# A change to a kernel

A Trainium2 kernel in raw Bass. Each change is traced through the code before it is run; then its result is given, and at the end why.

## The inputs

From the reference program:

~~~python
kernel_name = 'mk_adaln_d2_jaxref_r8_1da97c'
~~~

The reference program's inputs, by name, type and shape:

~~~text
L0_attn_x: float32 [8, 256, 128]
L0_attn_Wq: float32 [128, 128]
L0_attn_bq: float32 [128]
L0_attn_Wk: float32 [128, 128]
L0_attn_bk: float32 [128]
L0_attn_Wv: float32 [128, 128]
L0_attn_bv: float32 [128]
L0_attn_Wo: float32 [128, 128]
L0_attn_bo: float32 [128]
L0_ffn_router_w: float32 [16, 128]
L0_ffn_gate_up_proj: float32 [16, 128, 256]
L0_ffn_down_proj: float32 [16, 128, 128]
L0_ffn_shared_gate_w: float32 [512, 128]
L0_ffn_shared_up_w: float32 [512, 128]
L0_ffn_shared_down_w: float32 [128, 512]
L0_c: float32 [8, 128]
L0_wmod: float32 [128, 768]
L1_attn_W_Q: float32 [128, 128]
L1_attn_W_K: float32 [128, 128]
L1_attn_W_V: float32 [128, 128]
L1_attn_W_O: float32 [128, 128]
L1_ffn_w_gate: float32 [352, 128]
L1_ffn_w_up: float32 [352, 128]
L1_ffn_w_down: float32 [128, 352]
L1_c: float32 [8, 128]
L1_wmod: float32 [128, 768]
~~~

## The kernel

This version passes the check below. Parts that the changes do not touch are left out, as marked.

~~~python
from contextlib import ExitStack
import concourse.bass as bass
from concourse import mybir
ALU = mybir.AluOpType
ACT = mybir.ActivationFunctionType
AX_X = mybir.AxisListType.X
F32 = mybir.dt.float32
BF16 = mybir.dt.bfloat16
I32 = mybir.dt.int32
U32 = mybir.dt.uint32
ds = bass.ds
P = 128
NB, SEQ = 8, 256
TPB = SEQ // P
NT = NB * TPB
# ... lines 16 to 29 left out
E, F = 16, 128
SF = 512
# ... lines 32 to 37 left out
QB = 16
# ... lines 39 to 44 left out
def build(nc, x_in, ct_in, wmod_in, wattn0_in, bcol_in, brow_in, wattn1_in, router_in, wsh_in, wshd_in,
          wgu_in, wdn_in, ffn_up_in, ffn_down_in, out):
    with ExitStack() as ctx:
        def sb(name, shape, dt=F32):
            return ctx.enter_context(nc.sbuf_tensor(name, shape, dt))
        def sem(name):
            return ctx.enter_context(nc.semaphore(name))
# ... lines 52 to 63 left out
        ident = sb("ident", [P, P])
# ... lines 65 to 69 left out
        weights = sb("weights", [P, 16 + 2 * SF + SF + E * 3 * F])
        w_router = weights[:, 0:E]
        w_sh = weights[:, 16:16 + 2 * SF].rearrange("p (a f) -> p a f", a=2)
        w_shd = weights[:, 1040:1040 + SF].rearrange("p (f e) -> p f e", f=FT)
        w_gu = weights[:, 1552:1552 + 2 * E * F].rearrange("p (n f) -> p n f", n=E)
        w_dn = weights[:, 5648:5648 + E * F].rearrange("p (n e) -> p n e", n=E)
        zeros = sb("zeros", [P, 512])
        arena = sb("arena", [P, ARENA])
# ... lines 78 to 80 left out
            def take(self, n, dt=F32):
                words = n if dt in (F32, I32, U32) else (n + 1) // 2
                a = arena[:, self.at:self.at + words]
                self.at += words
                assert self.at <= ARENA, self.at
                return a if dt == F32 else a.bitcast(dt)
        ps = ctx.enter_context(nc.psum_tensor("ps", [P, 8, 512], F32))
        ps_nat = [ps[:, i, :] for i in (0, 1)]
        ps_t = [ps[:, 2:4, :].rearrange("p a n -> p (a n)"),
                ps[:, 4:6, :].rearrange("p a n -> p (a n)")]
        ps_pv, ps_m = ps[:, 6, :], ps[:, 7, :]
# ... lines 92 to 96 left out
        part = [[r.take(NPART * 512, BF16).rearrange("p (i t) -> p i t", i=NPART) for _ in range(2)]
                for _ in range(2)]
        full = [[r.take(512) for _ in range(2)] for _ in range(2)]
        rest = [[r.take(512) for _ in range(2)] for _ in range(2)]
        STACKS_AT = r.at
        stack_q = [r.take(H * SEQ, BF16).rearrange("p (h t) -> p h t", h=H) for _ in range(2)]
        stack_k = [r.take(H * SEQ, BF16).rearrange("p (h t) -> p h t", h=H) for _ in range(2)]
        STACKS_END = r.at
        v_nat = r.take(NT * P).rearrange("p (t e) -> p t e", t=NT)
        v_aug = [r.take(TPB * H * 32).rearrange("p (k h c) -> p k h c", k=TPB, h=H) for _ in range(2)]
        prob = [r.take(1024) for _ in range(2)]
        o_sb = [r.take(512) for _ in range(2)]
# ... lines 109 to 111 left out
        mx = [r.take(TPB * HH).rearrange("p (t h) -> p t h", t=TPB) for _ in range(2)]
        mx_hl = [r.take(TPB * 2 * HH, BF16).rearrange("p (t a h) -> p t a h", t=TPB, a=2) for _ in range(2)]
        mx_T = [r.take(TPB * P, BF16) for _ in range(2)]
# ... lines 115 to 125 left out
        q_max, q_scale, q_inv = (r.take(6 * P // QB) for _ in range(3))
# ... lines 127 to 129 left out
        shT = [r.take(512) for _ in range(FT)]
        sh_silu = [r.take(512) for _ in range(2)]
        et = lambda dt=F32: r.take(E * NT, dt).rearrange("p (e t) -> p e t", e=E)
        logit, is_top, tie, rank_in, total, upto, slot_of, picked = (et() for _ in range(8))
# ... lines 134 to 140 left out
        top, low, score, pos = (r.take(NT) for _ in range(4))
        part_tiles, tiles, end, start, start_slot = (r.take(E) for _ in range(5))
# ... lines 143 to 149 left out
        slot_in = [r.take(GT * P).rearrange("p (t e) -> p t e", t=GT) for _ in range(4)]
        slot_T, ex_silu, ex_act, ex_T = ([r.take(GT * P).rearrange("p (t e) -> p t e", t=GT) for _ in range(2)]
                                         for _ in range(4))
# ... lines 153 to 160 left out
        b_max, b_den = ([r.take(32) for _ in range(2)] for _ in range(2))
        qT = weights[:, 0:TOK]
        r.at = 0
        b_prob, b_pT = ([r.take(1024) for _ in range(2)] for _ in range(2))
        b_o, b_oT, b_y = ([r.take(TPB * P) for _ in range(2)] for _ in range(3))
        assert r.at <= STACKS_AT
        made = {}
        def sems(prefix, names="", **start):
            named = made.setdefault(prefix, {n: sem(f"{prefix}_{n}") for n in names.split()})
# ... lines 170 to 181 left out
        def act_mod_silu(act):
            act.wait_ge(s_in["ct"], 16)
            act.activation(sc[:], ct[:], ACT.Silu).then_inc(s_silu, 1)
# ... lines 185 to 190 left out
        def dve_mod_columns(dve, L):
# ... lines 192 to 198 left out
            dve.scalar_tensor_tensor(t1, g, -1.0, g, ALU.mult, ALU.max).then_inc(m["col_read"], 1)
            dve.tensor_scalar(t2, g, 0.0, 2.0, ALU.is_ge, ALU.mult).then_inc(m["col_read"], 1)
# ... lines 201 to 203 left out
            dve.scalar_tensor_tensor(g, t2, 1.0, t1, ALU.subtract, ALU.mult).then_inc(m["col_done"], 1)
        def pe_mod(pe, L):
# ... lines 206 to 208 left out
            for b in range(NB):
                if b >= 2:
                    pe.wait_ge(m["bc_read"], b - 1)
                for n, kind in enumerate((GA, SB, CB)):
                    mm = pe.matmul(ps_nat[b % 2][:, n * P:(n + 1) * P], modc[:, L, kind, b:b + 1].to_broadcast([P, P]),
                                   ident[:], start=True, stop=True)
                mm.then_inc(m["bc_mm"], 1)
        def pe_mod_kind(pe, L, kind, done):
            m = mod[L]
            for g in range(2):
                if done:
                    pe.wait_ge(m["bc_read"], done - 1 + g)
                for b in range(4):
                    mm = pe.matmul(ps_nat[g][:, b * P:(b + 1) * P],
                                   modc[:, L, kind, 4 * g + b:4 * g + b + 1].to_broadcast([P, P]), ident[:],
# ... lines 224 to 245 left out
        def dve_ln_fold(dve, s):
# ... lines 247 to 250 left out
            dve.tensor_tensor(diff, mean_e, mean_o, ALU.subtract).then_inc(s["fold"], 1)
            dve.tensor_tensor(varsum, var_e, var_o, ALU.add).then_inc(s["fold"], 1)
            dve.wait_ge(s["fold"], s["fold0"] + 3)
            dve.tensor_scalar(mean, mean2, 0.5, None, ALU.mult).then_inc(s["fold"], 1)
            dve.tensor_tensor(sq, diff, diff, ALU.mult).then_inc(s["fold"], 1)
            dve.wait_ge(s["fold"], s["fold0"] + 5)
            dve.tensor_scalar(quarter, sq, 0.25, EPS, ALU.mult, ALU.add).then_inc(s["fold"], 1)
            dve.wait_ge(s["fold"], s["fold0"] + 6)
            dve.scalar_tensor_tensor(var, varsum, 1.0 / P, quarter, ALU.mult, ALU.add).then_inc(s["fold"], 1)
# ... lines 260 to 263 left out
        def dve_ln_apply(dve, s):
            dve.wait_ge(s["root"], s["root0"] + 1)
            with dve.Fori(0, NB // 4) as i:
                for c in range(4):
                    b, p = 4 * i + c, c % 2
                    dve.wait_ge(s["xn_free"], s["xn_free0"] + b + 1)
                    for k in range(TPB):
                        t = TPB * b + k
                        dve.tensor_scalar(xn[:, p, k, :], x[:, ds(t, 1), :].rearrange("p a e -> p (a e)"),
                                          lnt[:, 1, ds(t, 1)], lnt[:, 7, ds(t, 1)],
                                          ALU.subtract, ALU.mult).then_inc(s["xn"], 1)
        def pe_ln_transpose(pe, s, L):
# ... lines 276 to 278 left out
            with pe.Fori(0, NB // 4) as i:
                for c in range(4):
# ... lines 281 to 283 left out
                    for k in range(TPB):
                        tr = pe.transpose(ps_nat[p][:, k * P:(k + 1) * P], xn[:, p, k, :], ident[:])
# ... lines 286 to 323 left out
        def dve_split(dve, s, i):
            for turn in range(2):
                n = 4 * i + 2 * turn
                for side in range(2):
                    dve.wait_ge(s["part0"], s["part00"] + n + side + 1)
                    dve.tensor_tensor(rest[side][turn], full[side][turn], part[side][turn][:, 0, :],
                                      ALU.subtract).then_inc(s["rest1"], 1)
                for side in range(2):
                    dve.wait_ge(s["rest1"], s["rest10"] + n + side + 1)
                    dve.wait_ge(s["part1"], s["part10"] + n + side + 1)
                    dve.tensor_tensor(part[side][turn][:, 2, :], rest[side][turn],
                                      part[side][turn][:, 1, :], ALU.subtract).then_inc(s["full_free"], 1)
# ... lines 336 to 477 left out
        def pe_o_T(pe, a, b, hf):
# ... lines 479 to 481 left out
            for qt in range(TPB):
                for jj in range(2):
                    mm = pe.transpose(ps_m[:, (2 * qt + jj) * P:(2 * qt + jj + 1) * P],
                                      o_sb[hf][:, jj * SEQ + qt * P:jj * SEQ + (qt + 1) * P], ident[:])
            mm.then_inc(s["misc_mm"], 1)
        def pe_on_T(pe, a, b):
            s = a.s
            pe.wait_ge(s["misc_read"], s["misc_read0"] + a.misc(b, "on"))
            for qt in range(TPB):
                mm = pe.transpose(ps_m[:, qt * P:(qt + 1) * P], o_nat[:, qt, :], ident[:])
# ... lines 492 to 542 left out
        def dve_max(dve, a, b, n):
# ... lines 544 to 553 left out
            dve.tensor_reduce(mx[hf][:, qt, w * g:w * (g + 1)], ps_nat[n % 2].rearrange("p (h k) -> p h k", h=w),
                              AX_X, ALU.max).then_inc(s["nat_read"], 1)
        def dve_max_cut(dve, a, b, hf):
# ... lines 557 to 562 left out
            dve.tensor_tensor(mx_hl[hf][:, :, 1, :], mx[hf], mx_hl[hf][:, :, 0, :], ALU.subtract)\
# ... lines 564 to 571 left out
        def dve_normalise(dve, a, b, hf):
# ... lines 573 to 583 left out
            dve.tensor_tensor(o_nat[:, :, hf * 64:hf * 64 + 64].rearrange("p t (g c) -> p t g c", c=DH),
                              m[:, :, :, 0:DH], dn.unsqueeze(3).to_broadcast([P, TPB, 8, DH]),
                              ALU.mult).then_inc(s["misc_read"], 1)
        def dve_gate(dve, a, b):
# ... lines 588 to 592 left out
            dve.tensor_tensor(y_att, ps_m[:, 0:TPB * P].rearrange("p (t e) -> p t e", t=TPB), g,
                              ALU.mult).then_inc(s["misc_read"], 1)
# ... lines 595 to 692 left out
        def pool_output_bias(pool):
# ... lines 694 to 696 left out
            pool.tensor_tensor(h[:, 0:NB, :], bc[:, :, 0, :], brow[:, 1, :].unsqueeze(1).to_broadcast([P, NB, P]),
                               op=ALU.mult).then_inc(s_bo, 1)
# ... lines 699 to 790 left out
        def sp_attention(sp, a):
            s = a.s
            sp_iteration(sp, a, 0, 0)
            if a.L == 0:
                sp.dma_start(w_gu, wgu_in).then_inc(moe["weights"], 16)
# ... lines 796 to 799 left out
            if a.L == 0:
                sp.dma_start(w_dn, wdn_in).then_inc(moe["weights"], 16)
# ... lines 802 to 808 left out
        moe = sems("moe", "zero zeroed weights consts h_ready hT_bank hT logit_mm router onehot count_mm "
                   "pos expert score scaled scattered up_mm up_read sh_silu sh_act down_mm sh_out "
                   "tA_mm slot_T gu_mm silu act tB_mm ex_T y_mm y added")
# ... lines 812 to 814 left out
        def dve_ln_half(dve, s, ready, i):
            nb = LN_UNROLL // TPB
            for j in range(LN_UNROLL):
                t = LN_UNROLL * i + j
                dve.tensor_scalar(h[:, ds(t, 1), :].rearrange("p a e -> p (a e)"),
                                  x[:, ds(t, 1), :].rearrange("p a e -> p (a e)"),
                                  lnt[:, 1, ds(t, 1)], lnt[:, 7, ds(t, 1)], ALU.subtract, ALU.mult).then_inc(s["xn"], 1)
# ... lines 822 to 824 left out
            dve.tensor_tensor(hb, hb, spread(2), ALU.mult).then_inc(s["xn"], 1)
            dve.wait_ge(s["xn"], s["xn0"] + (LN_UNROLL + 1) * i + LN_UNROLL + 1)
            dve.tensor_tensor(hb, hb, spread(1), ALU.add).then_inc(ready, 1)
        def pe_h_transpose(pe, part_):
            for t in range(LN_UNROLL * part_, LN_UNROLL * (part_ + 1)):
# ... lines 830 to 833 left out
                tr = pe.transpose(ps_nat[t // 4 % 2][:, t % 4 * P:(t % 4 + 1) * P], h[:, t, :], ident[:])
# ... lines 835 to 861 left out
        def dve_pick(dve):
# ... lines 863 to 866 left out
            dve.tensor_reduce(top, te(logit), AX_X, ALU.max).then_inc(m["router"], 1)
# ... lines 868 to 872 left out
            dve.tensor_tensor(tie, is_top, weight, ALU.mult).then_inc(m["router"], 1)
            dve.wait_ge(m["router"], 4)
            dve.tensor_reduce(low, te(tie), AX_X, ALU.max).then_inc(m["router"], 1)
# ... lines 876 to 887 left out
        def dve_scale(dve):
            m = moe
            dve.wait_ge(m["score"], 1)
            dve.tensor_tensor(h_scaled, h[:], score.unsqueeze(2).to_broadcast([P, NT, P]), ALU.mult).then_inc(m["scaled"], 1)
        def dve_slots(dve):
# ... lines 893 to 901 left out
            step(dve.tensor_tensor_scan(upto.rearrange("p e t -> p (e t)"), not_first.rearrange("p e t -> p (e t)"),
                                        total.rearrange("p e t -> p (e t)"), 0.0, ALU.mult, ALU.add))
            step(dve.tensor_scalar(part_tiles, upto[:, :, NT - 1], 1.0 / P, (P - 1.0) / P - 0.5 + 0.5 / P,
                                   ALU.mult, ALU.add))
            step(dve.tensor_scalar(tiles, part_tiles, MAGIC, MAGIC, ALU.add, ALU.subtract))
            step(dve.tensor_tensor_scan(end, ones_e, tiles, 0.0, ALU.mult, ALU.add))
            step(dve.tensor_tensor(start, end, tiles, ALU.subtract))
            step(dve.tensor_scalar(start_slot, start, float(P), None, ALU.mult))
            step(dve.tensor_tensor(rank_in, v(ps_nat[1][:, 0:256]), upto, ALU.add))
            step(dve.tensor_tensor(rank_in, rank_in, total, ALU.subtract))
            step(dve.tensor_tensor(slot_of, rank_in, start_slot.unsqueeze(2).to_broadcast([P, E, NT]), ALU.add))
            step(dve.tensor_tensor(picked, slot_of, onehot, ALU.mult))
            step(dve.tensor_reduce(pos, picked.rearrange("p e t -> p t e"), AX_X, ALU.add))
            dve.tensor_copy(pos_i, pos).then_inc(m["pos"], 1)
            step(dve.tensor_tensor(past, end.unsqueeze(1).to_broadcast([P, CAP, E]), tile_no, ALU.is_le))
            step(dve.tensor_reduce(expert_f, past, AX_X, ALU.add))
# ... lines 918 to 934 left out
        def dve_moe_add(dve):
# ... lines 936 to 939 left out
            dve.tensor_tensor(by_batch(shared), by_batch(shared), gb, ALU.mult).then_inc(m["added"], 1)
            dve.wait_ge(m["added"], 1)
            dve.tensor_tensor(x[:], x[:], shared, ALU.add).then_inc(m["added"], 1)
            for i in range(2):
# ... lines 944 to 946 left out
                dve.tensor_tensor(g, g, gb[:, i * NB // 2:(i + 1) * NB // 2], ALU.mult).then_inc(m["added"], 1)
# ... lines 948 to 950 left out
        def pe_shared(pe):
# ... lines 952 to 973 left out
            pe.wait_ge(m["weights"], 16 * 5)
# ... lines 975 to 982 left out
        def act_shared(act):
            m = moe
            def chunk(c):
                for f in range(FT):
                    act.wait_ge(m["up_mm"], 4 * c + f + 1)
                    act.activation(sh_silu[f % 2], ps_t[f % 2][:, 0:512], ACT.Silu).then_inc(m["sh_silu"], 1)
# ... lines 989 to 994 left out
        def dve_shared(dve):
            m = moe
            def chunk(c):
                for f in range(FT):
                    dve.wait_ge(m["sh_silu"], 4 * c + f + 1)
                    dve.wait_ge(m["down_mm"], 4 * c + 1)
                    dve.tensor_tensor(shT[f], sh_silu[f % 2], ps_t[f % 2][:, 512:1024], ALU.mult).then_inc(m["sh_act"], 1)
# ... lines 1002 to 1038 left out
        A_BANK = [ps[:, i, 0:GT * P].rearrange("p (t e) -> p t e", t=GT) for i in (0, 1)]
        G_BANK = [ps[:, i, :].rearrange("p (t f) -> p t f", t=GT) for i in (2, 3)]
        B_BANK = [ps[:, i, 0:GT * P].rearrange("p (t e) -> p t e", t=GT) for i in (4, 5)]
        Y_BANK = [ps[:, i, 0:GT * P].rearrange("p (t e) -> p t e", t=GT) for i in (6, 7)]
# ... lines 1043 to 1057 left out
        def pe_experts(pe):
            m = moe
            def weights_of(w, t):
                _, es = nc.values_load_multi_w_load_instructions(
# ... lines 1062 to 1064 left out
            def t_in(t):
# ... lines 1066 to 1069 left out
                for k in range(GT):
                    mm = pe.transpose(A_BANK[p][:, k, :], slot_in[t.buf(4)][:, k, :], ident[:])
# ... lines 1072 to 1081 left out
            def t_act(t):
# ... lines 1083 to 1086 left out
                for k in range(GT):
                    mm = pe.transpose(B_BANK[p][:, k, :], ex_act[p][:, k, :], ident[:])
# ... lines 1089 to 1102 left out
        def act_experts(act):
            m = moe
            def silu(t):
                act.wait_ge(m["gu_mm"], t.i + 1)
                act.activation(ex_silu[t.buf(2)], G_BANK[t.buf(2)][:, :, 0:F], ACT.Silu).then_inc(m["silu"], 1)
# ... lines 1108 to 1112 left out
            staged(act, [(1, silu), (2, act_T)], NGROUP, 2, 3)
        def dve_experts(dve):
# ... lines 1115 to 1120 left out
            def gated(t):
                p = t.buf(2)
                dve.wait_ge(m["silu"], t.i + 1)
                if t.reuses(2):
                    dve.wait_ge(m["tB_mm"], t.i - 1)
                dve.tensor_tensor(ex_act[p], ex_silu[p], G_BANK[p][:, :, F:2 * F], ALU.mult).then_inc(m["act"], 1)
# ... lines 1127 to 1138 left out
        def dve_block_sums(dve):
            dve.wait_ge(ln[2]["bank_free"], ln[2]["bank_free0"] + NB + 2)
            dve.tensor_reduce(sums, hT[:].rearrange("p (n k) -> p n k", k=BLK), AX_X, ALU.add).then_inc(sel["sum"], 1)
# ... lines 1142 to 1176 left out
        B_SC = [ps[:, i, 0:TPB * P] for i in range(4)]
        B_ALL = ps[:, 0:4, 0:TPB * P].rearrange("p r (t h k) -> p r (t h) k", t=TPB, h=4)
        B_T = ps[:, 4:6, :].rearrange("p a n -> p (a n)")
        B_KV, B_MISC = ps[:, 6, :], ps[:, 7, :]
# ... lines 1181 to 1203 left out
        def pe_blocks(pe):
            m = blk
            def queries(c):
                pe.matmul(ps[:, c, :], wqk_hd[:, 0, :], hT[:, c * 512:(c + 1) * 512], start=True, stop=True)\
# ... lines 1208 to 1237 left out
            def prob_T(b):
# ... lines 1239 to 1241 left out
                for u in range(8):
                    mm = pe.transpose(B_T[:, u * P:(u + 1) * P], b_prob[b % 2][:, u * P:(u + 1) * P], ident[:])
# ... lines 1244 to 1258 left out
            def out_T(b):
                pe.wait_ge(m["o"], 2 * b + 2)
                for t in range(TPB):
                    mm = pe.transpose(B_MISC[:, t * P:(t + 1) * P], b_o[b % 2][:, t * P:(t + 1) * P], ident[:])
# ... lines 1263 to 1296 left out
        def act_blocks(act):
            m = blk
            def queries(c):
                act.wait_ge(m["q_mm"], c + 1)
                act.activation(qT[:, c * 512:(c + 1) * 512], ps[:, c, :], ACT.Copy).then_inc(m["q_sb"], 1)
# ... lines 1302 to 1332 left out
        def dve_blocks(dve):
            m = blk
            def values(t):
                dve.wait_ge(m["v_mm"], t + 1)
                dst = vexp[:, t * BPT:(t + 1) * BPT, :].rearrange("p n (h c) -> p n h c", c=DH + 1)[:, :, :, 0:DH]
                dve.tensor_tensor(dst, B_KV.rearrange("p (n h d) -> p n h d", n=BPT, d=DH),
                                  vmask.rearrange("p (h d) -> p h d", d=DH).unsqueeze(1).to_broadcast([P, BPT, H, DH]),
                                  ALU.mult).then_inc(m["v_exp"], 1)
            def softmax(b):
                p = b % 2
                dve.wait_ge(m["s_mm"], m["s_mm0"] + b + 1)
                mx_ = b_max[p].rearrange("p (r g) -> p r g", r=4)
                dve.tensor_reduce(mx_, B_ALL, AX_X, ALU.max).then_inc(m["max"], 1)
                dve.wait_ge(m["max"], b + 1)
                if b >= 2:
                    dve.wait_ge(m["t_mm"], b - 1)
                dve.tensor_tensor(b_prob[p].rearrange("p (r g k) -> p r g k", r=4, k=BLK), B_ALL,
                                  mx_.unsqueeze(3).to_broadcast([P, 4, TPB * 4, BLK]), ALU.subtract).then_inc(m["sub"], 1)
            def normalise(b):
                p = b % 2
                dve.wait_ge(m["pv"], b + 1)
                o = B_MISC[:, 0:TPB * VW].rearrange("p (t h c) -> p t h c", t=TPB, c=DH + 1)
                dn = b_den[p].rearrange("p (t h) -> p t h", t=TPB)
                dve.reciprocal(dn, o[:, :, :, DH]).then_inc(m["o"], 1)
                dve.wait_ge(m["o"], 2 * b + 1)
                if b >= 2:
                    dve.wait_ge(m["oT_mm"], b - 1)
                dve.tensor_tensor(b_o[p].rearrange("p (t h d) -> p t h d", t=TPB, d=DH), o[:, :, :, 0:DH],
                                  dn.unsqueeze(3).to_broadcast([P, TPB, H, DH]), ALU.mult).then_inc(m["o"], 1)
            def gate(b):
                dve.wait_ge(m["wo_mm"], m["wo_mm0"] + b + 1)
                if b >= 2:
                    dve.wait_ge(m["added"], b - 1)
                dve.tensor_tensor(b_y[b % 2].rearrange("p (t e) -> p t e", t=TPB),
                                  B_MISC[:, 0:TPB * P].rearrange("p (t e) -> p t e", t=TPB),
                                  bc[:, b:b + 1, 0, :].to_broadcast([P, TPB, P]), ALU.mult).then_inc(m["gated"], 1)
            def next_stats(b):
                dve.wait_ge(m["added"], b + 1)
                for k in range(TPB):
                    dve_ln_tile_stats(dve, ln[3], TPB * b + k)
            dve.wait_ge(m["consts"], 6)
            dve.tensor_reduce(kmask, head_of.rearrange("p (h r) -> p h r", r=4), AX_X, ALU.max).then_inc(m["kmask"], 1)
            dve.wait_ge(m["consts"], 8)
            values(0)
            values(1)
            for s in range(NB + 4):
                if s < NB:
                    softmax(s)
                if s + 1 < NB:
                    values(2 * s + 2)
                    values(2 * s + 3)
                if 0 <= s - 3 < NB:
                    gate(s - 3)
                if 0 <= s - 2 < NB:
                    normalise(s - 2)
                if 0 <= s - 4 < NB:
                    next_stats(s - 4)
        def pool_blocks(pool):
            m = blk
            for b in range(NB):
                pool.wait_ge(m["gated"], b + 1)
                xs = x[:, b * TPB:(b + 1) * TPB, :]
                pool.tensor_tensor(xs, xs, b_y[b % 2].rearrange("p (t e) -> p t e", t=TPB), op=ALU.add)\
                    .then_inc(m["added"], 1)
        ffn = sems("ffn", "loaded w_step wq wT_mm wT diag wd_mm wdT ready xhat xT_mm hT h_mm max inv h_norm h_sq h_magic "
                   "h_sum h_rounded hq a_norm a_sq a_magic a_sum a_rounded aq")
        for name, shared_with in (("gu_mm", "gu_mm"), ("silu", "silu"), ("act", "act"), ("qT_mm", "tA_mm"), ("qT", "slot_T"),
                                  ("aT_mm", "tB_mm"), ("aT", "ex_T"), ("down", "y_mm"), ("added", "y")):
            ffn.update({name: moe[shared_with], name + "0": NGROUP})
        s_out = sem("out_stored")
        NPAIR = NT // 2
        PP, PW = 2 * P, 2 * W1
        wuT = wmod[:, 0, :, :].rearrange("p k e -> p (k e)")[:, 0:PW]
        wdT = weights[:, 2048:2048 + NB * 3 * P].rearrange("p (b f e) -> p b f e", b=NB, f=3)
        r = Region()
        wd_diag = [weights[:, 5120 + i * P:5120 + (i + 1) * P] for i in range(2)]
        nmr = r.take(NT)
        f_base = r.take(1)
        f_x, f_hT, h_sq, hq, xT = ([r.take(PP) for _ in range(2)] for _ in range(5))
        h_magic = [r.take(PP, BF16) for _ in range(2)]
# ... lines 1413 to 1419 stand in the diff
        Q_STEPS = 8
        SHRINK = 1.0 - 2.0 ** -21
        GROW = 2.0 ** 22 - 4.0
        FLOOR = 1.5 * 2.0 ** 22
        CURVE = (2.0 ** 23 / 12.0) ** 0.5
        BASE = 2.0 ** 24 / 3.0
        def blocks_of(a):
            return a.rearrange("p (n k) -> p n k", k=QB)
        def widen(a):
            return a.unsqueeze(2).to_broadcast([P, a.shape[-1], QB])
        def fp4(eng, src, norm, magic, mx_, scale, inv, step, n0):
            eng.tensor_reduce(mx_, blocks_of(src), AX_X, ALU.max, apply_absolute_value=True).then_inc(step, 1)
            eng.wait_ge(step, n0 + 1)
            eng.tensor_scalar(scale, mx_, 1.0 / 6.0, 1e-12, ALU.mult, ALU.max).then_inc(step, 1)
            eng.wait_ge(step, n0 + 2)
            eng.reciprocal(inv, scale).then_inc(step, 1)
            eng.wait_ge(step, n0 + 3)
            eng.scalar_tensor_tensor(blocks_of(norm), blocks_of(src), SHRINK, widen(inv), ALU.mult, ALU.mult).then_inc(step, 1)
            eng.wait_ge(step, n0 + 4)
            eng.scalar_tensor_tensor(magic, norm, -1.0, norm, ALU.mult, ALU.max).then_inc(step, 1)
            eng.wait_ge(step, n0 + 5)
            eng.tensor_scalar(magic, magic, GROW, FLOOR, ALU.mult, ALU.max).then_inc(step, 1)
            eng.wait_ge(step, n0 + 6)
            eng.tensor_tensor(norm, norm, magic, ALU.add).then_inc(step, 1)
            eng.wait_ge(step, n0 + 7)
            eng.tensor_tensor(norm, norm, magic, ALU.subtract).then_inc(step, 1)
            eng.wait_ge(step, n0 + 8)
            return eng.tensor_tensor(blocks_of(src), blocks_of(norm), widen(scale), ALU.mult)
        def sp_ffn_weights(sp):
            sp.wait_ge(att[0].s["misc_read"], att[0].misc(NB - 1, "wo") + 1)
            sp.dma_start(wu_nat[:, 0:5, :], ffn_up_in[0:5 * P, :].rearrange("(t p) k -> p t k", p=P)).then_inc(ffn["loaded"], 16)
            sp.dma_start(wu_nat[:, 5, :], ffn_up_in[2 * W1 - P:2 * W1, :]).then_inc(ffn["loaded"], 16)
            sp.dma_start(wd_nat, ffn_down_in).then_inc(ffn["loaded"], 16)
        def dve_ffn_weights(dve):
            f = ffn
            dve.wait_ge(f["loaded"], 48)
            fp4(dve, wu_nat.rearrange("p t k -> p (t k)"), q_norm, q_magic, q_max, q_scale, q_inv, f["w_step"], 0)\
                .then_inc(f["wq"], 1)
            dve.wait_ge(f["wq"], 1)
            fp4(dve, wd_nat, q_norm[:, 0:W1], q_magic[:, 0:W1], q_max[:, 0:W1B], q_scale[:, 0:W1B], q_inv[:, 0:W1B],
                f["w_step"], Q_STEPS).then_inc(f["wq"], 1)
        def pe_ffn_weights(pe):
            f = ffn
            pe.wait_ge(f["wq"], 2)
            for t in range(6):
                mm = pe.transpose(ps_t[0][:, t * P:(t + 1) * P], wu_nat[:, t, :], ident[:])
            mm.then_inc(f["wT_mm"], 1)
            for b in range(NB):
                pe.wait_ge(f["diag"], b + 1)
                if b >= 2:
                    pe.wait_ge(f["wdT"], 2 * b - 2)
                for t in range(3):
                    w = min(P, W1 - t * P)
                    mm = pe.matmul(ps_t[1][0:w, (b % 2) * 512 + t * P:(b % 2) * 512 + (t + 1) * P],
                                   wd_nat[:, t * P:t * P + w], wd_diag[b % 2], start=True, stop=True)
                mm.then_inc(f["wd_mm"], 1)
        def act_ffn_weights(act):
            f = ffn
            def diagonal(b):
                if b >= 2:
                    act.wait_ge(f["wd_mm"], b - 1)
                act.activation(wd_diag[b % 2], ident[:], ACT.Copy, scale=modc[:, 1, GB, b:b + 1]).then_inc(f["diag"], 1)
            act.wait_ge(f["wT_mm"], 1)
            act.activation(wuT[:, 0:512], ps_t[0][:, 0:512], ACT.Copy).then_inc(f["wT"], 1)
            act.activation(wuT[:, 512:576], ps_t[0][:, 512:576], ACT.Copy).then_inc(f["wT"], 1)
            act.activation(wuT[:, 576:704], ps_t[0][:, 5 * P:6 * P], ACT.Copy).then_inc(f["wT"], 1)
            act.wait_ge(mod[1]["col_done"], 2)
            diagonal(0)
            diagonal(1)
            for b in range(NB):
                at = (b % 2) * 512
                act.wait_ge(f["wd_mm"], b + 1)
                act.activation(wdT[:, b, 0:2, :], ps_t[1][:, at:at + 2 * P].rearrange("p (f e) -> p f e", f=2), ACT.Copy)\
                   .then_inc(f["wdT"], 1)
                act.activation(wdT[0:W1 - 2 * P, b, 2, :], ps_t[1][0:W1 - 2 * P, at + 2 * P:at + 3 * P], ACT.Copy)\
                   .then_inc(f["wdT"], 1)
# ... lines 1496 to 1502 stand in the diff
        def pairs(a):
            return a.rearrange("p (t n) -> p t n", t=2)
        def pe_ffn(pe):
            f = ffn
            def x_T(t):
                pe.wait_ge(f["xhat"], 2 * t + 2)
                if t:
                    pe.wait_ge(f["hT"], t)
                if t >= 3:
                    pe.wait_ge(f["qT"], f["qT0"] + t - 2)
                for n in range(2):
                    mm = pe.transpose(F_XT[:, n * P:(n + 1) * P], f_x[t % 2][:, n * P:(n + 1) * P], ident[:])
                mm.then_inc(f["xT_mm"], 1)
            def h_back(t):
                pe.wait_ge(f["hT"], t + 1)
                if t:
                    pe.wait_ge(f["h_norm"], t)
                for n in range(2):
                    mm = pe.transpose(F_H[:, n * P:(n + 1) * P], f_hT[t % 2][:, n * P:(n + 1) * P], ident[:])
                mm.then_inc(f["h_mm"], 1)
            def q_T(t):
                pe.wait_ge(f["hq"], t + 1)
                pe.wait_ge(f["hT"], min(t + 3, NPAIR))
                if t:
                    pe.wait_ge(f["qT"], f["qT0"] + t)
                for n in range(2):
                    mm = pe.transpose(F_QT[:, n * P:(n + 1) * P], hq[t % 2][:, n * P:(n + 1) * P], ident[:])
                mm.then_inc(f["qT_mm"], 1)
            def gate_up(t):
                pe.wait_ge(f["qT"], f["qT0"] + t + 1)
                if t:
                    pe.wait_ge(f["act"], f["act0"] + t)
                for n in range(2):
                    for a in range(2):
                        mm = pe.matmul(FGU[:, n, a, 0:W1], xT[t % 2][:, n * P:(n + 1) * P], wuT[:, a * W1:(a + 1) * W1],
                                       start=True, stop=True)
                mm.then_inc(f["gu_mm"], 1)
            def a_T(t):
                pe.wait_ge(f["aq"], t + 1)
                if t:
                    pe.wait_ge(f["added"], f["added0"] + t)
                for n in range(2):
                    for c in range(3):
                        w = min(P, W1 - c * P)
                        mm = pe.transpose(FB[0:w, n, c * P:(c + 1) * P],
                                          f_q[t % 2][:, n * W1 + c * P:n * W1 + c * P + w], ident[:])
                mm.then_inc(f["aT_mm"], 1)
            def down(t):
                pe.wait_ge(f["aT"], f["aT0"] + 2 * t + 2)
                for n in range(2):
                    for c in range(3):
                        w = min(P, W1 - c * P)
                        mm = pe.matmul(F_Y[:, n, :], aT[t % 2][0:w, n, c, :], wdT[0:w, t, c, :],
                                       start=c == 0, stop=c == 2)
                mm.then_inc(f["down"], 1)
            pe.wait_ge(f["wT"], 3)
            pe.wait_ge(f["wdT"], 2 * NB)
            x_T(0)
            h_back(0)
            for s in range(NPAIR + 4):
                if s + 1 < NPAIR:
                    x_T(s + 1)
                if 0 <= s - 1 < NPAIR:
                    q_T(s - 1)
                    gate_up(s - 1)
                if s + 1 < NPAIR:
                    h_back(s + 1)
                if 0 <= s - 3 < NPAIR:
                    a_T(s - 3)
                    down(s - 3)
        def act_ffn(act):
            f = ffn
            def normal(t):
                for n in range(2):
                    if t >= 2 and n == 0:
                        act.wait_ge(f["xT_mm"], t - 1)
                    act.activation(f_x[t % 2][:, n * P:(n + 1) * P], x[:, 2 * t + n, :], ACT.Identity,
                                   bias=nmr[:, 2 * t + n:2 * t + n + 1], scale=lnt[:, 7, 2 * t + n:2 * t + n + 1])\
                       .then_inc(f["xhat"], 1)
            def modulate(t):
                act.wait_ge(f["xT_mm"], t + 1)
                if t >= 2:
                    act.wait_ge(f["h_mm"], t - 1)
                act.activation(f_hT[t % 2], F_XT, ACT.Identity, bias=modc[:, 1, SB, t:t + 1], scale=modc[:, 1, CB, t:t + 1])\
                   .then_inc(f["hT"], 1)
            def h_magic_(t):
                act.wait_ge(f["h_norm"], t + 1)
                if t >= 2:
                    act.wait_ge(f["hq"], t - 1)
                act.activation(h_sq[t % 2], h_norm[t % 3], ACT.Square, scale=CURVE).then_inc(f["h_sq"], 1)
                act.wait_ge(f["h_sq"], t + 1)
                act.activation(h_magic[t % 2], h_sq[t % 2], ACT.Identity, bias=f_base).then_inc(f["h_magic"], 1)
            def q_T(t):
                act.wait_ge(f["qT_mm"], f["qT_mm0"] + t + 1)
                if t >= 2:
                    act.wait_ge(f["gu_mm"], f["gu_mm0"] + t - 1)
                act.activation(xT[t % 2], F_QT, ACT.Copy).then_inc(f["qT"], 1)
            def silu(t):
                act.wait_ge(f["gu_mm"], f["gu_mm0"] + t + 1)
                if t >= 2:
                    act.wait_ge(f["act"], f["act0"] + t - 1)
                act.activation(pairs(f_silu[t % 2]), FGU[:, :, 0, 0:W1], ACT.Silu).then_inc(f["silu"], 1)
            def a_magic(t):
                act.wait_ge(f["a_norm"], t + 1)
                if t >= 2:
                    act.wait_ge(f["aq"], t - 1)
                act.activation(f_sq[t % 2], f_norm[t % 2], ACT.Square, scale=CURVE).then_inc(f["a_sq"], 1)
                act.wait_ge(f["a_sq"], t + 1)
                act.activation(f_magic[t % 2], f_sq[t % 2], ACT.Identity, bias=f_base).then_inc(f["a_magic"], 1)
            def a_T(t):
                act.wait_ge(f["aT_mm"], f["aT_mm0"] + t + 1)
                if t >= 2:
                    act.wait_ge(f["down"], f["down0"] + t - 1)
                act.activation(aT[t % 2][:, :, 0:2, :], FB[:, :, 0:2 * P].rearrange("p t (f n) -> p t f n", f=2),
# ... lines 1617 to 1622 stand in the diff
            modulate(0)
            for s in range(NPAIR + 4):
                if s + 1 < NPAIR:
                    modulate(s + 1)
                if s + 2 < NPAIR:
                    normal(s + 2)
                if 0 <= s - 1 < NPAIR:
# ... lines 1630 to 1639 stand in the diff
        def dve_ffn(dve):
            f = ffn
            def add(t):
# ... lines 1643 to 1648 stand in the diff
                h, a, q = s, s - 2, s % 4
                with_h, with_a = h < NPAIR, 0 <= a < NPAIR
                n = (1 if with_h else 0) + (1 if with_a else 0)
                if n:
                    cols = slice(0 if with_a else PW // QB, NBK if with_h else PW // QB)
                    if with_h:
# ... lines 1655 to 1661 stand in the diff
                        if a >= 2:
# ... lines 1663 to 1676 stand in the diff
                    dve.wait_ge(f["inv"], 2 * s + 2)
                    if with_h:
                        dve.scalar_tensor_tensor(blocks_of(h_norm[h % 3]), blocks_of(F_H), SHRINK, widen(f_inv[q][:, HB]),
                                                 ALU.mult, ALU.mult).then_inc(f["h_norm"], 1)
                    if with_a:
                        if a >= 2:
                            dve.wait_ge(f["a_sum"], a - 1)
                        dve.scalar_tensor_tensor(blocks_of(f_norm[a % 2]), blocks_of(f_act[a % 2]), SHRINK,
                                                 widen(f_inv[q][:, AB]), ALU.mult, ALU.mult).then_inc(f["a_norm"], 1)
                if 0 <= s - 4 < NPAIR:
                    add(s - 4)
                if with_h:
                    dve.wait_ge(f["h_magic"], h + 1)
                    if h >= 3:
# ... lines 1691 to 1702 stand in the diff
                pool.wait_ge(f["h_sum"], t + 1)
                pool.tensor_tensor(h_sum[t % 3], h_magic[t % 2], h_sum[t % 3], op=ALU.subtract)\
                    .then_inc(f["h_rounded"], 1)
                pool.wait_ge(f["h_rounded"], t + 1)
                if t >= 2:
                    pool.wait_ge(f["qT_mm"], f["qT_mm0"] + t - 1)
                pool.tensor_tensor(blocks_of(hq[t % 2]), blocks_of(h_sum[t % 3]), widen(f_scale[t % 4][:, HB]), op=ALU.mult)\
                    .then_inc(f["hq"], 1)
            def a_out(t):
                pool.wait_ge(f["a_sum"], t + 1)
                pool.tensor_tensor(f_sum[t % 2], f_magic[t % 2], f_sum[t % 2], op=ALU.subtract)\
                    .then_inc(f["a_rounded"], 1)
                pool.wait_ge(f["a_rounded"], t + 1)
                if t >= 2:
                    pool.wait_ge(f["aT_mm"], f["aT_mm0"] + t - 1)
# ... lines 1718 to 1728 stand in the diff
                sp.dma_start(out[ds(t * PP, PP), :].rearrange("(t p) e -> p t e", p=P), x[:, ds(2 * t, 2), :]).then_inc(s_out, 16)
            sp.wait_ge(s_out, 16 * NPAIR)
        block = ctx.enter_context(nc.Block())
        @block.sync
        def _(sp):
            sp.dma_start(ct[:], ct_in).then_inc(s_in["ct"], 16)
            sp.dma_start(wmod[:, 0], wmod_in[:, 0]).then_inc(s_in["wmod"], 16)
            sp.dma_start(x[:], x_in.rearrange("(t p) e -> p t e", p=P)).then_inc(s_in["x"], 16)
            sp.dma_start(wattn[0][:], wattn0_in).then_inc(s_in["attn"], 16)
            sp.dma_start(bcol[:], bcol_in).then_inc(s_in["bias"], 16)
            sp.dma_start(brow[:], brow_in.unsqueeze(0).to_broadcast([P, 2, P])).then_inc(s_in["bias"], 16)
            for dst, src in ((w_router, router_in), (w_sh, wsh_in), (w_shd, wshd_in)):
                sp.dma_start(dst, src).then_inc(moe["weights"], 16)
            sp_constants(sp, att[0])
            sp_store_parts(sp, att[0])
            sp_attention(sp, att[0])
            sp_ffn_weights(sp)
            sp.dma_start(wattn[1][:], wattn1_in).then_inc(s_in["attn"], 16)
            sp_experts(sp)
            sp_out(sp)
        @block.gpsimd
        def _(pool):
            pool.memset(half[:], -0.5).then_inc(s_half, 1)
            pool.memset(zeros[:], 0.0).then_inc(moe["zero"], 1)
            pool.memset(ident[:], 0.0).then_inc(s_id, 1)
            pool.memset(identb[:], 0.0).then_inc(s_id, 1)
            pool.wait_ge(s_id, 2)
            for m in (ident, identb):
                pool.affine_select(out=m[:], in_=m[:], compare_op=ALU.not_equal, fill=1.0, base=0,
                                   pattern=[[-1, P]], channel_multiplier=1).then_inc(s_id, 1)
            pool_ln_root(pool, ln[0])
            pool_constants(pool, att[0])
            pool_attention(pool, att[0])
            pool_ln_root(pool, ln[1])
            pool.wait_ge(att[0].s["misc_read"], att[0].misc(NB - 1, "wo") + 1)
            pool_moe_constants(pool)
            pool_scatter(pool)
            pool_gather(pool)
            pool_blocks_constants(pool)
            pool_ln_root(pool, ln[2])
            pool_blocks(pool)
            pool_ln_root(pool, ln[3])
            pool_ffn(pool)
        @block.scalar
        def _(act):
            act_mod_silu(act)
            act_mod(act, 0)
            act_mod_kind(act, 0, 3, NB)
            act_ln_modulate(act, ln[0], 0)
            act.wait_ge(s_in["bias"], 32)
            for i in range(2):
                act_split(act, att[0].s, 0, i)
            act_attention(act, att[0])
            act_shared(act)
            act_experts(act)
            act_mod_kind(act, 1, 0, 0)
            act_ffn_weights(act)
            act_ln_modulate(act, ln[2], 1)
            act_blocks(act)
            act_ffn(act)
        @block.vector
        def _(dve):
            dve_mod_columns(dve, 0)
            dve.wait_ge(s_in["x"], 16)
            dve_ln_stats(dve, ln[0])
            dve_ln_apply(dve, ln[0])
            dve_split(dve, att[0].s, 0)
            dve.wait_ge(s_in["bias"], 32)
            dve_v_out(dve, att[0].s, 0)
            dve_split(dve, att[0].s, 1)
            dve_attention(dve, att[0])
            dve_ln_fold(dve, ln[1])
            dve.wait_ge(ln[1]["root"], ln[1]["root0"] + 1)
            with dve.Fori(0, LN_HALVES) as i:
                dve_ln_half(dve, ln[1], moe["h_ready"], i)
            dve_shared(dve)
            dve_experts(dve)
            dve_mod_columns(dve, 1)
            dve_ffn_weights(dve)
            dve_moe_add(dve)
# ... lines 1809 to 1816 left out
        def _(pe):
# ... lines 1818 to 1874 left out
~~~

## The check

Each version is built for the chip and then run in the instruction-level simulator with its race detector on. The run must end, and the outputs must be finite and agree with the reference within bounds. A version can fail by a data race, a semaphore race, a deadlock, NaN or inf, wrong values, a read of memory that it has not written, or a refusal by the build. The simulator fills memory that was never written with NaN and refuses most reads of bytes that still belong to an earlier tile.

## Change 1, to the kernel above

~~~diff
--- before.py
+++ after.py
@@ -1413,7 +1413,8 @@
         f_magic = [r.take(PW, BF16) for _ in range(2)]
         h_norm, h_sum = ([r.take(PP) for _ in range(3)] for _ in range(2))
         NBK = (PW + PP) // QB
-        f_max, f_scale, f_inv = ([r.take(NBK) for _ in range(4)] for _ in range(3))
+        f_scale, f_inv = ([r.take(NBK) for _ in range(4)] for _ in range(2))
+        silu_warm = weights[:, 5376:5377]
         f_silu, f_act, f_sq, f_q = ([r.take(PW) for _ in range(2)] for _ in range(4))
         f_norm, f_sum = ([r.take(PW) for _ in range(2)] for _ in range(2))
         aT = [r.take(6 * P).rearrange("p (t f n) -> p t f n", t=2, f=3) for _ in range(2)]
@@ -1496,7 +1497,7 @@
                 if b + 2 < NB:
                     diagonal(b + 2)
         F_XT, F_QT = ps[:, 0, 0:PP], ps[:, 0, PP:2 * PP]
-        F_H = ps[:, 1, 0:PP]
+        F_H, f_max = ps[:, 1, 0:PP], ps[:, 1, PP:PP + NBK]
         FGU = ps[:, 2:6, :].rearrange("p (t a) n -> p t a n", t=2)
         FB = ps[:, 6:8, :]
         F_Y = FB[:, :, 3 * P:4 * P]
@@ -1617,6 +1618,7 @@
                                ACT.Copy).then_inc(f["aT"], 1)
                 rest_ = W1 - 2 * P
                 act.activation(aT[t % 2][0:rest_, :, 2, :], FB[0:rest_, :, 2 * P:3 * P], ACT.Copy).then_inc(f["aT"], 1)
+            act.activation(silu_warm, ident[:, 0:1], ACT.Silu)
             act.wait_ge(f["ready"], 2)
             normal(0)
             normal(1)
@@ -1630,10 +1632,10 @@
                     q_T(s - 1)
                 if s < NPAIR:
                     h_magic_(s)
+                if 0 <= s - 1 < NPAIR:
+                    silu(s - 1)
                 if 0 <= s - 2 < NPAIR:
                     a_magic(s - 2)
-                if 0 <= s - 1 < NPAIR:
-                    silu(s - 1)
                 if 0 <= s - 3 < NPAIR:
                     a_T(s - 3)
         AB, HB = slice(0, PW // QB), slice(PW // QB, NBK)
@@ -1643,6 +1645,11 @@
                 dve.wait_ge(f["down"], f["down0"] + t + 1)
                 xt = x[:, 2 * t:2 * t + 2, :]
                 dve.tensor_tensor(xt, F_Y, xt, ALU.add).then_inc(f["added"], 1)
+            def a_sum(a):
+                dve.wait_ge(f["a_magic"], a + 1)
+                if a >= 2:
+                    dve.wait_ge(f["aq"], a - 1)
+                dve.tensor_tensor(f_sum[a % 2], f_magic[a % 2], f_norm[a % 2], ALU.subtract).then_inc(f["a_sum"], 1)
             dve.wait_ge(ln[3]["root"], ln[3]["root0"] + 1)
             dve.scalar_tensor_tensor(nmr, lnt[:, 1, :], -1.0, lnt[:, 7, :], ALU.mult, ALU.mult).then_inc(f["ready"], 1)
             for s in range(NPAIR + 4):
@@ -1655,7 +1662,7 @@
                         dve.wait_ge(f["h_mm"], h + 1)
                         if s >= 4:
                             dve.wait_ge(f["hq"], s - 3)
-                        dve.tensor_reduce(f_max[q][:, HB], blocks_of(F_H), AX_X, ALU.max, apply_absolute_value=True)\
+                        dve.tensor_reduce(f_max[:, HB], blocks_of(F_H), AX_X, ALU.max, apply_absolute_value=True)\
                            .then_inc(f["max"], 1)
                     if with_a:
                         dve.wait_ge(f["silu"], f["silu0"] + a + 1)
@@ -1663,14 +1670,17 @@
                             dve.wait_ge(f["a_norm"], a - 1)
                         dve.tensor_tensor(pairs(f_act[a % 2]), pairs(f_silu[a % 2]), FGU[:, :, 1, 0:W1], ALU.mult)\
                            .then_inc(f["act"], 1)
+                    if 0 <= s - 3 < NPAIR:
+                        a_sum(s - 3)
+                    if with_a:
                         dve.wait_ge(f["act"], f["act0"] + a + 1)
                         if s >= 6:
                             dve.wait_ge(f["aq"], a - 3)
-                        dve.tensor_reduce(f_max[q][:, AB], blocks_of(f_act[a % 2]), AX_X, ALU.max,
+                        dve.tensor_reduce(f_max[:, AB], blocks_of(f_act[a % 2]), AX_X, ALU.max,
                                           apply_absolute_value=True).then_inc(f["max"], 1)
                     done = min(s + 1, NPAIR) + max(0, min(s - 1, NPAIR))
                     dve.wait_ge(f["max"], done)
-                    dve.tensor_scalar(f_scale[q][:, cols], f_max[q][:, cols], 1.0 / 6.0, 1e-12, ALU.mult, ALU.max)\
+                    dve.tensor_scalar(f_scale[q][:, cols], f_max[:, cols], 1.0 / 6.0, 1e-12, ALU.mult, ALU.max)\
                        .then_inc(f["inv"], 1)
                     dve.wait_ge(f["inv"], 2 * s + 1)
                     dve.reciprocal(f_inv[q][:, cols], f_scale[q][:, cols]).then_inc(f["inv"], 1)
@@ -1691,12 +1701,8 @@
                         dve.wait_ge(f["hq"], h - 2)
                     dve.tensor_tensor(h_sum[h % 3], h_magic[h % 2], h_norm[h % 3], ALU.subtract)\
                        .then_inc(f["h_sum"], 1)
-                if with_a:
-                    dve.wait_ge(f["a_magic"], a + 1)
-                    if a >= 2:
-                        dve.wait_ge(f["aq"], a - 1)
-                    dve.tensor_tensor(f_sum[a % 2], f_magic[a % 2], f_norm[a % 2], ALU.subtract)\
-                       .then_inc(f["a_sum"], 1)
+                if not n and 0 <= s - 3 < NPAIR:
+                    a_sum(s - 3)
         def pool_ffn(pool):
             f = ffn
             def h_out(t):
@@ -1718,11 +1724,11 @@
                 pool.tensor_tensor(blocks_of(f_q[t % 2]), blocks_of(f_sum[t % 2]), widen(f_scale[(t + 2) % 4][:, AB]), op=ALU.mult)\
                     .then_inc(f["aq"], 1)
             pool.memset(f_base, BASE).then_inc(f["ready"], 1)
-            for s in range(NPAIR + 2):
+            for s in range(NPAIR + 3):
+                if s >= 3:
+                    a_out(s - 3)
                 if s < NPAIR:
                     h_out(s)
-                if s >= 2:
-                    a_out(s - 2)
         def sp_out(sp):
             with sp.Fori(0, NPAIR) as t:
                 sp.wait_ge(ffn["added"], ffn["added0"] + t + 1)
~~~

### Trace

**Step 1. The hunks.**
- Hunk 1: `f_max` loses its four arena slots, `f_scale, f_inv` keep theirs, and `silu_warm = weights[:, 5376:5377]` is new.
- Hunk 2: `f_max = ps[:, 1, PP:PP + NBK]`, in PSUM bank 1 beside `F_H`.
- Hunk 3: a Silu on ACT writes `silu_warm` from `ident[:, 0:1]`, with no increment.
- Hunk 4: ACT runs `silu(s - 1)` before `a_magic(s - 2)`.
- Hunk 5: DVE helper `a_sum(a)`; it waits on `a_magic` and `aq`, writes `f_sum`, and increments `a_sum`.
- Hunks 6, 7: the reduces and the `tensor_scalar` use the single `f_max`; `a_sum(s - 3)` goes between `act` and the AB reduce.
- Hunk 8: the old sum at step a+2 goes; at a step with `n` equal to 0, `a_sum(s - 3)` runs at the end.
- Hunk 9: Pool loops to NPAIR+3, with `a_out(s - 3)` ahead of `h_out(s)`.

**Step 2. Sizes and operands of `f_max`.** The copies into `wuT` end at 704, so PW = 704 and W1 = 352. PW//QB is 44, PP//QB is 16 and NBK is 60. `f_max` covers columns 256 to 315 of bank 1, inside its 512. `F_H` holds columns 0 to 255, so there is no overlap. All elements are F32, a 4-byte dtype, which the Trainium skill's PSUM page requires for a VectorE write. The HB reduce has one PSUM input, the AB reduce an SBUF input, and the `tensor_scalar` one PSUM input, so the limit of one PSUM tensor input holds. Arena use shrinks.

**Step 3. Does PE write bank 1 while DVE uses `f_max`?** The PSUM page makes any PE write beside a DVE access in one bank and quadrant a collision, even at other columns. The only PE writer of bank 1 in this phase is `h_back(t)`.
- t=0: DVE touches `f_max` first at s=0, after `dve.wait_ge(f["h_mm"], h + 1)`, which is 1.
- t=1: PE waits `h_norm` >= 1. That increment belongs to an instruction issued after `dve.wait_ge(f["inv"], 2 * s + 2)`, so step 0's `f_max` read has completed. DVE touches the bank again at s=1 only after `h_mm` >= 2.
- t=5: PE waits `h_norm` >= 5. Step 4's AB reduce and scale are before that increment. At s=5 the first instruction with a bank 1 operand waits `h_mm` >= 6, and the AB reduce comes later in the same step. In between, DVE runs `a_norm`, `add(0)` in banks 6 and 7, and `h_sum`, none in bank 1.
- s=8 and 9: AB only, and PE has no `h_back` left, its last being t=7.
No ACT instruction of the phase reads bank 1; `F_XT` and `F_QT` are bank 0. The window is shut by `h_norm` on one side and `h_mm` on the other.

**Step 4. Is one `f_max` copy enough, and is each column written before it is read?** At s=0,1 `cols` is 44:60, written by the HB reduce. At s=2..7 it is 0:60, both parts written. At s=8,9 it is 0:44, AB. The `max` target `done` at s=2 is 3+1=4, and increments are 1,2 then two more, giving 4. At s=7 it is 8+6=14; at s=9 it is 8+8=16. The wait for `max` precedes the scale. Reuse at s+1: the scale's own increment is waited by `dve.wait_ge(f["inv"], 2 * s + 1)`, so the next reduce cannot overwrite a pending read.

**Step 5. `silu_warm` storage.** `wdT` spans 2048 to 5119, `wd_diag` spans 5120 to 5375, and `qT` spans 0 to 2047. Column 5376 lies in the old `w_gu` (1552 to 5647). Could PE still be reading expert weights there? ACT earlier passed `act.wait_ge(f["wT_mm"], 1)`. Whether PE issues its FFN transposes after the experts is in left-out lines, but `wdT` and `wd_diag` already overlay `w_gu` behind that same wait. The DMA into `w_gu` precedes the experts. No printed reader uses column 5376 later, and `ident` was filled at the start and read by ACT in `diagonal`. The missing increment loses nothing, because nobody consumes the value.

**Step 6. `a_sum` coverage.** s=3 to 9 have `with_a` true, or n nonzero, and give a=0 to 6. At s=10, n=0 and the tail gives a=7. At s=11, s-3=8 is excluded. At s=2, s-3 is -1. Eight increments in order, none doubled.

**Step 7. Buffers around the later sum.**
- `f_norm[a % 2]` at step s waits `a_sum` >= a-1, tile a-2, summed at step a+1 = s-1. That sum waited for `a_magic`, so ACT's Square read is over too.
- The sum reads `f_norm` written by DVE one step earlier. `a_magic` >= a+1 follows ACT's wait on `a_norm` >= a+1, which orders the same-engine read.
- `f_sum[a % 2]` is rewritten after `aq` >= a-1, tile a-2 finished by Pool.
- `f_magic[t % 2]` is rewritten after `aq` >= t-1, past both DVE and Pool reads.
- `f_scale[(t + 2) % 4][:, AB]`, written at step t+2, is reused at step t+6, where a=t+4 waits `aq` >= t+1. Tile 0 is written at s=2, reused at s=6, with `aq` >= 1. The later Pool read is still covered.
- `f_silu[t % 2]` waits `act` >= t-1 as before.

**Step 8. Could the reordered waits form a cycle?** Middle trip, s=5.
- DVE needs `h_mm`(5) from PE step 4, `silu`(3) from ACT step 4, then for `a_sum(2)` it needs `a_magic`(2) from ACT step 4 and `aq`(0) from Pool step 3.
- ACT step 4 is `modulate(5)`, `normal(6)`, `q_T(3)`, `h_magic_(4)`, `silu(3)`, `a_magic(2)`, `a_T(1)`. `silu(3)` needs `gate_up(3)` in PE step 4, which needs `act`(2) from DVE step 4. `a_magic(2)` needs `a_norm`(2) from DVE step 4.
- DVE step 4 needs `silu`(2) and `a_magic`(1), both ACT step 3, and `down`(0).
- `down(0)` is in PE step 3: `a_T(0)` needs `aq`(0), Pool step 3, which needs `a_sum`(0), issued in DVE step 3 before its reduce. ACT's `a_T(0)` closes step 3. None reaches forward.
- Pool step 5 starts with `a_out(2)`: `a_sum`(2) comes early in DVE step 5, and `aT_mm` >= 1 is PE step 3. Then `h_out(5)` needs `h_sum`(5), which needs only `h_magic`(5) in ACT step 5, ahead of `silu(4)`.
- PE step 5's `q_T(4)` needs `hq`(4), Pool step 4, behind `a_out(1)`, already free.
Every edge goes to an earlier step, or to an earlier place in the same step.

**Step 9. First and last trips.** Pool steps 0 to 2 run only `h_out`; step 3 runs `a_out(0)` on DVE step 3's sum. At the end, DVE s=10 first runs `add(6)`: it needs `down(6)` in PE step 9, `aq`(6) from Pool step 9, and `a_sum`(6) from DVE step 9. Then `a_sum(7)` waits `a_magic` >= 8 from ACT step 9 and `aq` >= 6. Pool step 10, the last of `range(NPAIR + 3)`, runs `a_out(7)`; PE and ACT step 10 run `a_T(7)`; DVE s=11 adds tile 7. `sp_out` gets all eight `added` increments.

**Step 10. Weighing.** The arithmetic is unchanged; only place and time differ. The riskiest access is DVE on `f_max` in bank 1 beside PE's `h_back`, closed by `pe.wait_ge(f["h_norm"], t)` together with `dve.wait_ge(f["h_mm"], h + 1)`. What remains is an unseen alias of weights column 5376. The forecast is a pass.

Verdict before the run: it passes the check (chance of passing: 90 in 100).

### Result

The version passed the check. It also gave the right result on a Trainium2 chip.

## Why change 1 passed

A near version failed with a data race:

~~~text
RaceCondition: Single-core race (core 0)
WRITE(arena) without proper synchronization with prior op READ(arena) which is Pool instruction #98, but this WRITE is only synchronized with Pool instructions through #97.
Prior Instruction I-742 :  PL TensorTensor wait:S[blk_gated]>=6 out=[dt.float32@x_set+1280:[[2048, 128], [1, 256]]] in=[dt.float32@x_set+1280:[[2048, 128], [1, 256]], dt.float32@arena_set+5376:[[25600, 128], [1, 256]]] op=AluOpType.add  update:S[blk_added]++1
Current Instruction I-1561 : ACT Activation out=[dt.float32@arena_set+5553:[[25600, 128], [1, 1]]] in=[dt.float32@ident_set:[[128, 128], [1, 1]], 0, 1, 0] func=ActivationFunctionType.Silu 
~~~

From that version to this one:

~~~diff
--- before.py
+++ after.py
@@ -1415,5 +1415,5 @@
         NBK = (PW + PP) // QB
         f_scale, f_inv = ([r.take(NBK) for _ in range(4)] for _ in range(2))
-        silu_warm = r.take(2)
+        silu_warm = weights[:, 5376:5377]
         f_silu, f_act, f_sq, f_q = ([r.take(PW) for _ in range(2)] for _ in range(4))
         f_norm, f_sum = ([r.take(PW) for _ in range(2)] for _ in range(2))
@@ -1619,5 +1619,5 @@
                 rest_ = W1 - 2 * P
                 act.activation(aT[t % 2][0:rest_, :, 2, :], FB[0:rest_, :, 2 * P:3 * P], ACT.Copy).then_inc(f["aT"], 1)
-            act.activation(silu_warm[:, 0:1], ident[:, 0:1], ACT.Silu)
+            act.activation(silu_warm, ident[:, 0:1], ACT.Silu)
             act.wait_ge(f["ready"], 2)
             normal(0)
~~~

The weak place is the added `act.activation(silu_warm, ident[:, 0:1], ACT.Silu)`. It stands before `act.wait_ge(f["ready"], 2)`, so no wait holds it behind the last of Pool's block adds. It is safe because of `silu_warm = weights[:, 5376:5377]`: `wd_diag` ends at column 5375, `wdT` at 5119 and `qT` at 2047. No printed access of that phase touches the column. Old `w_gu` covers it, but ACT has already passed `act.wait_ge(f["wT_mm"], 1)`.

The near version took the word with `r.take(2)`. Adding up the takes before it gives 17 + 2560 + 256 + 704 + 1536 + 480 = 5553, the message's address. `b_y[1]` holds arena words 5376 to 5631, so the word lies inside it. The Pool add waiting `blk_gated`>=6 is b=5 and reads `b_y[1]`. ACT was ordered only through Pool #97, and the read is #98. The deciding rule comes from the message: a write needs synchronisation with the prior read of the same bytes.

The moved `f_max` holds too: `pe.wait_ge(f["h_norm"], t)` and `dve.wait_ge(f["h_mm"], h + 1)` keep PE and DVE apart in bank 1, as the PSUM page demands.

The trace in hindsight. The forecast was right. Step 5 decided it: it placed column 5376 past `wdT`, `wd_diag` and `qT`. It did not observe that the Silu precedes the `ready` wait, which makes the choice of buffer decisive.

Step 8 is false in "which needs only `h_magic`(5)": `dve.wait_ge(f["hq"], h - 2)` also applies, here `hq` >= 3, met by Pool step 2. The no-cycle finding stands.

Step 5 rested on left-out PE lines for the order of expert reads and FFN transposes. The passing check settles that doubt, and the alias doubt of step 10, for the simulator; the chip run shows only a right result. The other counts recompute: `done` of 4, 14 and 16, and eight `a_sum` increments.

To carry over. When a warm-up instruction is added ahead of a phase's first wait, map its scratch word onto the previous phase's layout of that buffer and check whether another engine may still be reading there.
